# A change to a kernel

A Trainium2 kernel in raw Bass. Each change is traced through the code before it is run; then its result is given, and at the end why.

## The inputs

The reference program's inputs, by name, type and shape:

~~~text
L0_attn_x: float32 [8, 1024, 256]
L0_attn_Wq: float32 [16, 256, 16]
L0_attn_Wk: float32 [16, 256, 16]
L0_attn_Wv: float32 [16, 256, 16]
L0_ffn_Wg: float32 [256, 1024]
L0_ffn_bg: float32 [1024]
L0_ffn_Wu: float32 [256, 1024]
L0_ffn_bu: float32 [1024]
L0_ffn_Wd: float32 [1024, 256]
L0_ffn_bd: float32 [256]
L0_ffn_Wq: float32 [256, 512]
L0_ffn_keys: float32 [4, 64, 2, 64]
L0_ffn_down_embed: float32 [1024, 256]
L0_ffn_up_embed: float32 [1024, 256]
L1_attn_wq: float32 [128, 256]
L1_attn_wk: float32 [128, 256]
L1_attn_wv: float32 [128, 256]
L1_attn_wo: float32 [256, 128]
L1_ffn_Wm: float32 [256, 256]
L1_ffn_bm: float32 [256]
L1_ffn_expert_emb: float32 [32, 16]
L1_ffn_W1: float32 [16, 32, 128]
L1_ffn_b1: float32 [16, 128]
L1_ffn_W2: float32 [16, 128, 32]
L1_ffn_b2: float32 [16, 32]
L1_ffn_Wo: float32 [256, 256]
L1_ffn_bo: float32 [256]
~~~

## The kernel

This version passes the check below. Parts that the changes do not touch are left out, as marked.

~~~python
from contextlib import ExitStack
import numpy as np
import concourse.bass as bass
from concourse import mybir
F32 = mybir.dt.float32
BF16 = mybir.dt.bfloat16
F32R = mybir.dt.float32r
ALU = mybir.AluOpType
ACT = mybir.ActivationFunctionType
AX = mybir.AxisListType
P = 128
D = 256
DC = D // P
T = 1024
KT = T // P
BANK = 512
EPS = 1e-5
FAR = -1e30
# ... lines 19 to 21 left out
def tile_stats(nc, X, STATS, t):
    nc.vector.bn_stats(STATS[:, t, :], X[:, t, :])
def ln_scales(nc, STATS, MEAN, RS, tag, loads=None, consts=None):
    with ExitStack() as ctx:
# ... lines 26 to 28 left out
        with nc.Block() as block:
# ... lines 30 to 38 left out
            def _(dve):
                nc.vector.tensor_tensor(MEAN[:, :], STATS[:, :, 1], STATS[:, :, 4], ALU.add)
                nc.vector.tensor_tensor(DM, STATS[:, :, 1], STATS[:, :, 4], ALU.subtract)
                nc.vector.tensor_tensor(VE, STATS[:, :, 2], STATS[:, :, 5], ALU.add)
# ... lines 43 to 45 left out
                nc.vector.tensor_scalar(VE, VE, 1.0 / D, EPS, ALU.mult, ALU.add)
                dve.drain()
                nc.vector.scalar_tensor_tensor(out=VE, in0=DM, scalar=0.25, in1=VE,
                                               op0=ALU.mult, op1=ALU.add).then_inc(var_ready, 1)
# ... lines 50 to 57 left out
                nc.vector.tensor_scalar(R1, R1, -0.5, 1.5, ALU.mult, ALU.add)
# ... lines 59 to 64 left out
def causal_attention(nc, x, X, STATS, MEAN, RS, B, Wq, Wk, Wv, ident, identb):
    H, HS = Wq.shape[0], Wq.shape[2]
    HH = H // 2
    HV = HS + 1
    G = 4
    NPAIR = HH // 2
    PARTS_Q = (0, 0, 1)
    PARTS_K = (0, 1, 0)
    KR = len(PARTS_Q) * HS
    KW = 62
    KM = KW + 2
    SCALE = 1.0 / float(np.sqrt(D))
    NS = 2 * B
    MAXB = [((4, 0),), ((0, 0), (4, 1)), ((5, 0),), ((1, 0), (5, 1)), ((6, 0),), ((2, 0),), ((7, 0),), ((6, 1),),
            ((3, 0),), ((7, 1),)]
    GROUPS = [(g, c, kt) for g in range(2) for c in range(2) for kt in range(4 * (c + 1))]
    NG = len(GROUPS)
    NPT = 4
    LAG = 2
    def width(qt, kc):
        return min(BANK, (qt + 1) * P - kc * BANK)
    def first_query(c, kt):
        return max(kt * P - c * BANK, 0)
    def projections(n):
        return [("x", n, t) for t in range(KT) if n % 2 == 0] + [("p", n, u) for u in range(4)] if n < NS else []
    def value_units(n):
        return [("w", n, q) for q in range(2)] if n < NS else []
    def maxima(n, g):
        return [("m", n, g, pr, i, e) for i in range(len(MAXB)) for pr in range(2) for e in range(2)] if n < NS else []
    def share(u):
        return (BANK - first_query(*GROUPS[u[1] % NG][1:])) / BANK
# ... lines 96 to 103 left out
    def pair_load(pair):
        parts = MAXB[pair[0][4]]
        return 0.48 + len(parts) * width(*parts[0]) / BANK
    def step(n):
# ... lines 108 to 117 left out
        for units, at in ((ahead[:-4], turns), (ahead[-4:], projected), (value_units(n + 1), weighed)):
            first, last = at or (0, 0)
            spread += [(first + (last - first) * k / (len(units) - 1), unit) for k, unit in enumerate(units)]
# ... lines 121 to 154 left out
    ORDER += maxima(0, 0) + maxima(0, 1)[:6] + [("t", 0, 0)] + projections(1)[3:] + maxima(0, 1)[6:EARLY]
    for n in range(NS):
        ORDER += step(n)
    ORDER += [("v", NG * NS - 2), ("v", NG * NS - 1), ("o", 4 * NS - 1)]
    FRONT = [u for u in ORDER if u[0] in "xpwmto"]
    KF = {u: k for k, u in enumerate(FRONT)}
    BY_ACT = [u[0] in "xw" for u in FRONT]
    NFREE = [sum(BY_ACT[i] == BY_ACT[k] for i in range(k + 1)) for k in range(len(FRONT))]
    SPLITS = [u for u in FRONT if u[0] == "p"]
    MASKED = [i for i in range(NG * NS) if GROUPS[i % NG][2] // 4 == GROUPS[i % NG][1]]
    with ExitStack() as ctx:
        def sb(name, shape, dt=F32):
            return ctx.enter_context(nc.sbuf_tensor(name, shape, dt))
        def sem(name):
            return ctx.enter_context(nc.semaphore(name))
# ... lines 170 to 179 stand in the diff
        PC = sb("split_parts", [P, 3, 2, BANK], F32R)
        XN = sb("xn", [P, 2, D])
        M2 = sb("maxima", [P, HH, 2 * KT])
        NM = sb("row_max", [P, 2, G * KT])
        MP = sb("max_parts", [G * KT, 2, P], F32R)
        OS = sb("outT", [P, 2, BANK])
        RZ = sb("recip_sum", [P, 4, G])
        WS = [PT[:, 0, i, :].rearrange("p (c f h d) -> p c f d h", c=DC, f=2, h=HH) for i in range(2)]
        ON = OS[:, :, 0:4 * G * HS].rearrange("p a (t j d) -> p a t j d", t=4, j=G)
        F = [ctx.enter_context(nc.psum_tensor(f"front{i}", [P, BANK], F32)) for i in range(3)]
        ST = [ctx.enter_context(nc.psum_tensor(f"scoresT{i}", [P, 2, BANK], F32)) for i in range(2)]
        PV = ctx.enter_context(nc.psum_tensor("pv", [P, BANK], F32))
        stack_d = nc.dram_tensor("stack_scratch", [2, 2, KR, HH, T], F32).ap()
        max_d = nc.dram_tensor("max_scratch", [2, 2, 2, G * KT, P], F32).ap()
        x_in = sem("x0_in")
        later_in = [sem(f"x{b}_in") for b in range(1, B)]
        var_ready = sem("var_ready_a0")
        sd_ready = sem("sd_ready_a0")
        weights_in = sem("weights_in")
# ... lines 199 to 207 stand in the diff
        rounded = sem("rounded")
        masked = sem("masked")
        parts_stored = [sem(f"parts_stored{i}") for i in range(3)]
        stacks_in = [[sem(f"stacks_in{hf}{g}") for g in range(2)] for hf in range(2)]
        maxp_ready = sem("maxp_ready")
        maxp_stored = sem("maxp_stored")
        maxrows_in = [sem(f"maxrows_in{g}") for g in range(2)]
        rowmax_ready = sem("rowmax_ready")
        scores_ready = sem("scores_ready")
        probs_ready = sem("probs_ready")
        pv_done = sem("pv_done")
        out_ready = sem("out_ready")
        outs_added = sem("outs_added")
        STATS_AT = {3: 5, 4: 6, 5: 7}
        LN_AT = 4 * 6
        LN = [(0, KT), (KT, 5 * KT), (5 * KT, B * KT)]
        AHEAD = range(1, 5)
        LATER = range(5, B)
        def load_batch(queue, b, signal, parts=1):
            n = KT // parts
            for i in range(parts):
                queue.dma_start(X[:, KT * b + n * i:KT * b + n * (i + 1), :],
# ... lines 230 to 232 left out
        def _(sp):
            def store_parts(n, units=range(4)):
# ... lines 235 to 237 left out
                for u in units:
                    side, c = divmod(u, 2)
                    sp.wait_ge(freed[False], NFREE[KF["p", n, u]])
                    rows = stack_d[n % 2, side, :, :, c * BANK:(c + 1) * BANK].rearrange("(d s) h t -> s d h t", s=3)
                    for s, part in enumerate((PARTS_Q, PARTS_K)[side]):
                        sp.dma_start(rows[s], PC[:, (4 * n + u) % 3, part, :].bitcast(F32)).then_inc(parts_stored[(4 * n + u) % 3], 16)
            def load_stacks(n, g):
                hf = n % 2
# ... lines 246 to 250 left out
                for side, stack in enumerate((QS, KS)):
                    rows = stack_d[hf, side].rearrange("r (i e) t -> e r i t", e=2)
                    for e in range(2):
                        sp.dma_start(stack[64 * e:64 * e + KR, hf, 2 * g:2 * g + 2, :].bitcast(F32),
                                     rows[e, :, 2 * g:2 * g + 2]).then_inc(stacks_in[hf][g], 16)
            def row_maxima(n, g):
                hf = n % 2
                sp.wait_ge(maxp_ready, 2 * n + g + 1)
                sp.dma_start(max_d[hf, g].rearrange("s r t -> r s t"), MP[:, :, :].bitcast(F32)).then_inc(maxp_stored, 16)
                sp.wait_ge(maxp_stored, 16 * (2 * n + g + 1))
                rows = max_d[hf, g].rearrange("s (i e t) q -> e s i (t q)", i=2, e=2)
                for e in range(2):
                    sp.dma_start(QS[64 * e + KW:64 * e + KM, hf, 2 * g:2 * g + 2, :].bitcast(F32), rows[e])\
# ... lines 264 to 279 left out
            for n in range(NS):
                row_maxima(n, 1)
                if n + 2 < NS:
                    store_parts(n + 2)
                if n + 1 < NS:
                    row_maxima(n + 1, 0)
                if n + 2 < NS:
                    load_stacks(n + 2, 0)
                    load_stacks(n + 2, 1)
        @block.gpsimd
        def _(pool):
            def fill_rows(hf):
                for i, (stack, fill) in enumerate(((KS, 1.0), (QS, 0.0))):
                    for e in range(2):
                        nc.gpsimd.memset(stack[64 * e + 32:64 * e + 64, hf, :, :].bitcast(F32), fill).then_inc(rows_filled[hf], 1)
# ... lines 295 to 313 stand in the diff
                at = first_query(*GROUPS[i % NG][1:])
                tile = PT[:, i % NPT, :, at:at + P]
                nc.gpsimd.affine_select(out=tile, in_=tile, compare_op=ALU.is_ge, fill=0.0, base=0,
                                        pattern=[[0, G], [1, P]], channel_multiplier=-1).then_inc(masked, 1)
        @block.tensor
        def _(pe):
            def bank_free(k):
                if k >= 3:
                    pe.wait_ge(freed[BY_ACT[k - 3]], NFREE[k - 3])
            def turn_x(k, n, t):
                pe.wait_ge(xn_ready, KT * (n // 2) + t + 1)
                bank_free(k)
                for c in range(DC):
                    mm = nc.tensor.transpose(F[k % 3][:, c * P:(c + 1) * P], XN[:, t % 2, c * P:(c + 1) * P], ident[:, :])
                mm.then_inc(front_done, 1)
            def values(k, n, q):
                bank_free(k)
                hf = n % 2
                for t in range(4):
                    for c in range(DC):
                        mm = nc.tensor.matmul(F[k % 3][:, t * P:(t + 1) * P], XT[:, c, (4 * q + t) * P:(4 * q + t + 1) * P],
                                              wv[:, c, HH * hf:HH * (hf + 1), :], start=(c == 0), stop=(c == DC - 1))
                mm.then_inc(front_done, 1)
            def project(k, n, u):
                side, q = divmod(u, 2)
                hf = n % 2
                if u == 0 and hf == 0:
                    pe.wait_ge(freed[True], NFREE[KF["x", n, KT - 1]])
                if (n, u) == (0, 0):
                    pe.wait_ge(weights_turned, 2 * DC)
                bank_free(k)
                for c in range(DC):
                    mm = nc.tensor.matmul(F[k % 3][:, :], (wq, wk)[side][:, c, hf, :, :],
                                          XT[:, c, q * BANK:(q + 1) * BANK], start=(c == 0), stop=(c == DC - 1))
                mm.then_inc(front_done, 1)
            def score_rows(k, n, g, pr, i, e):
                hf, q = n % 2, 2 * g + pr
# ... lines 351 to 372 stand in the diff
                bank_free(k)
                nc.tensor.transpose(F[k % 3][0:G * KT, 0:P], NM[:, g, :], ident[:, :]).then_inc(front_done, 1)
            def turn_out(k, ph):
                pe.wait_ge(out_ready, ph + 1)
                bank_free(k)
                for t in range(4):
                    mm = nc.tensor.transpose(F[k % 3][:, t * P:(t + 1) * P], OS[:, ph % 2, t * P:(t + 1) * P], ident[:, :])
                mm.then_inc(front_done, 1)
            front = {"x": turn_x, "w": values, "p": project, "m": score_rows, "t": turn_maxima, "o": turn_out}
            def scores(i, pr):
                n, (g, c, kt) = i // NG, GROUPS[i % NG]
                hf, q = n % 2, 2 * g + pr
                if (c, kt, pr) == (0, 0, 0):
                    pe.wait_ge(maxrows_in[g], 16 * 2 * (n + 1))
                wait(pe, probs_ready, 2 * i + pr - 1)
                bank = ST[pr]
                at = first_query(c, kt)
                for e in range(2):
                    rows = slice(64 * e, 64 * e + KM)
                    mm = nc.tensor.matmul(bank[:, e, at:BANK], KS[rows, hf, q, kt * P:(kt + 1) * P],
                                          QS[rows, hf, q, c * BANK + at:(c + 1) * BANK], start=True, stop=True,
                                          tile_position=(64 * e, 0))
                mm.then_inc(scores_ready, 1)
            def weigh(i):
                n, (g, c, kt) = i // NG, GROUPS[i % NG]
                if i in MASKED:
                    pe.wait_ge(masked, MASKED.index(i) + 1)
                else:
                    pe.wait_ge(probs_ready, 2 * i + 2)
                if kt == 0:
# ... lines 403 to 409 stand in the diff
            for unit in ORDER:
                if unit[0] == "s":
                    scores(*unit[1:])
                elif unit[0] == "v":
                    weigh(*unit[1:])
                else:
                    front[unit[0]](KF[unit], *unit[1:])
        @block.scalar
        def _(act):
            def copy_out(ph):
                act.wait_ge(pv_done, NG * (ph // 4) + (4, 12, 16, 24)[ph % 4])
                if ph >= 2:
                    act.wait_ge(outs_added, ph - 1)
                nc.scalar.activation(OS[:, ph % 2, :], PV[:, :], ACT.Copy).then_inc(out_ready, 1)
            def turn_x(k, n, t):
                act.wait_ge(front_done, k + 1)
                nc.scalar.activation(XT[:, :, t * P:(t + 1) * P], F[k % 3][:, 0:D].rearrange("p (c t) -> p c t", c=DC),
                                     ACT.Copy).then_inc(freed[True], 1)
            def values(k, n, q):
                if q == 0 and n >= 2:
                    act.wait_ge(pv_done, NG * (n - 1))
# ... lines 431 to 437 stand in the diff
                at, uses = (4 * n + u) % 3, (4 * n + u) // 3
                wait(act, parts_stored[at], 16 * 3 * uses)
                act.wait_ge(front_done, k + 1)
                nc.scalar.activation(PC[:, at, 0, :], F[k % 3][:, :], ACT.Copy).then_inc(rounded, 1)
            def exponential(i, pr):
                g, c, kt = GROUPS[i % NG]
                at = first_query(c, kt)
                act.wait_ge(scores_ready, 2 * i + pr + 1)
                if pr == 0:
                    wait(act, pv_done, i - NPT + 1)
                nc.scalar.activation(PT[:, i % NPT, 2 * pr:2 * pr + 2, at:BANK], ST[pr][:, :, at:BANK], ACT.Exp,
                                     scale=SCALE).then_inc(probs_ready, 1)
                if pr == 1 and kt == 1 and i >= NG // 6:
                    if phase(i) - 1 == LN_AT + 1:
# ... lines 452 to 457 left out
            for w, dst in ((Wq, PT[:, 0, 0, :]), (Wk, PT[:, 0, 1, :]), (Wv, wv[:, :, :, :].rearrange("p c h d -> p (c h d)"))):
                for c in range(DC):
                    act.dma_start(dst.rearrange("p (c h d) -> p c h d", c=DC, h=H)[:, c], w[:, c * P:(c + 1) * P, :].rearrange("h p d -> p h d"))\
# ... lines 461 to 466 left out
            front = {"x": turn_x, "w": values, "p": project}
# ... lines 468 to 476 left out
        def _(dve):
            def stats(b):
                dve.wait_ge(later_in[b - 1] if b else x_in, 16 if b else 32)
                for t in range(KT):
                    tile_stats(nc, X, STATS, KT * b + t)
            def ln_begin(i):
# ... lines 483 to 486 left out
                nc.vector.tensor_tensor(M, S[:, :, 1], S[:, :, 4], ALU.add)
                nc.vector.tensor_tensor(dm, S[:, :, 1], S[:, :, 4], ALU.subtract)
                nc.vector.tensor_tensor(ve, S[:, :, 2], S[:, :, 5], ALU.add)
# ... lines 490 to 492 left out
                nc.vector.tensor_scalar(ve, ve, 1.0 / D, EPS, ALU.mult, ALU.add)
                dve.drain()
                nc.vector.scalar_tensor_tensor(out=ve, in0=dm, scalar=0.25, in1=ve, op0=ALU.mult, op1=ALU.add)\
                  .then_inc(var_ready, 1)
            def ln_end(i):
# ... lines 498 to 508 left out
                nc.vector.tensor_scalar(r1, r1, -0.5, 1.5, ALU.mult, ALU.add)
# ... lines 510 to 512 left out
            nc.vector.memset(M2[:, :, :], -3e38)
# ... lines 514 to 516 left out
            def norm(b, t):
                at = KT * b + t
                nc.vector.tensor_scalar(XN[:, t % 2, :], X[:, at, :], MEAN[:, at:at + 1], RS[:, at:at + 1],
                                        ALU.subtract, ALU.mult).then_inc(xn_ready, 1)
            def turn_x(k, n, t):
                if t == 0:
                    norm(n // 2, 0)
                    norm(n // 2, 1)
                if t + 2 < KT:
                    dve.wait_ge(front_done, k + 1)
                    norm(n // 2, t + 2)
            def project(k, n, u):
                dve.wait_ge(rounded, SPLITS.index(("p", n, u)) + 1)
                at = (4 * n + u) % 3
                nc.vector.tensor_tensor(PC[:, at, 1, :], F[k % 3][:, :], PC[:, at, 0, :].bitcast(F32), ALU.subtract)\
                  .then_inc(freed[False], 1)
            def row_max(k, n, g, pr, i, e):
# ... lines 534 to 543 stand in the diff
                    nc.vector.tensor_tensor(NM[:, g, :].rearrange("p (h t) -> p h t", h=G), both[:, :, :, 0],
                                            both[:, :, :, 1], ALU.max).then_inc(rowmax_ready, 1)
            def turn_maxima(k, n, g):
                wait(dve, maxp_stored, 16 * (2 * n + g))
                dve.wait_ge(front_done, k + 1)
                turned = F[k % 3][0:G * KT, 0:P]
                nc.vector.tensor_scalar(MP[:, 0, :], turned, -1.0, None, ALU.mult)
                dve.drain()
                nc.vector.scalar_tensor_tensor(out=MP[:, 1, :], in0=turned, scalar=-1.0, in1=MP[:, 0, :].bitcast(F32),
                                               op0=ALU.mult, op1=ALU.subtract).then_inc(freed[False], 1)
                dve.drain()
                dve.sem_inc(maxp_ready, 1)
            def add_out(k, ph):
                n, g, c = ph // 4, ph // 2 % 2, ph % 2
                b, hf = divmod(n, 2)
                dve.wait_ge(front_done, k + 1)
                o = F[k % 3][:, :].rearrange("p (t j e) -> p t j e", t=4, j=G)
                nc.vector.reciprocal(RZ[:, :, :], o[:, :, :, HS])
                dve.drain()
                nc.vector.tensor_tensor(ON[:, ph % 2], o[:, :, :, 0:HS], RZ[:, :, :].unsqueeze(3).to_broadcast([P, 4, G, HS]),
                                        ALU.mult).then_inc(freed[False], 1)
                dve.drain()
                cols = slice((hf * HH + g * G) * HS, (hf * HH + (g + 1) * G) * HS)
                tiles = slice(KT * b + 4 * c, KT * b + 4 * c + 4)
                nc.vector.tensor_tensor(X[:, tiles, cols], X[:, tiles, cols],
                                        ON[:, ph % 2].rearrange("p t j d -> p t (j d)"), ALU.add).then_inc(outs_added, 1)
                if (hf, g) == (1, 1):
                    dve.drain()
                    for t in range(4):
                        tile_stats(nc, X, STATS, KT * b + 4 * c + t)
# ... lines 574 to 589 left out
def expert_weights(nc, WQ, KY, DN, loaded, MT, DT, WQT, KB, ident, later_loads):
    NK, _, H, KD = KY.shape
# ... lines 592 to 594 left out
    with ExitStack() as ctx:
        PS = [ctx.enter_context(nc.psum_tensor(f"prep{i}", [P, BANK], F32)) for i in range(4)]
# ... lines 597 to 600 left out
        with nc.Block() as block:
# ... lines 602 to 605 left out
            def _(pe):
                def bank(n):
# ... lines 608 to 612 left out
                for s, r in PAIRS:
                    ps = bank(n)
# ... lines 615 to 619 left out
                for s, r in PAIRS:
                    nc.tensor.transpose(bank(n)[:, 0:NK],
# ... lines 622 to 624 left out
                for b in range(NB):
                    ps = bank(n)
# ... lines 627 to 631 left out
                for c in range(DC):
                    ps = bank(n)
                    for i, (s, r) in enumerate(PAIRS):
# ... lines 635 to 679 left out
def expert_ffn(nc, X, STATS, MEAN, RS, B, Wg, bg, Wu, bu, Wd, bd, Wq, keys, down, up, ident):
    H, NK, _, KD = keys.shape
# ... lines 682 to 687 left out
    TM = TT * P
    NM = B * KT // TT
    TOPK = 8
    ND = NB + FB
    with ExitStack() as ctx:
        def sb(name, shape, dt=F32):
            return ctx.enter_context(nc.sbuf_tensor(name, shape, dt))
        def sem(name):
            return ctx.enter_context(nc.semaphore(name))
# ... lines 697 to 709 left out
        S = sb("expert_weight", [P, TT, NE])
# ... lines 711 to 718 left out
        SUM = sb("weight_sum", [P, TT])
# ... lines 720 to 745 left out
        def later_loads(sp):
            for dst, src in moves:
                sp.dma_start(dst, src, allow_slow_non_contiguous=True).then_inc(weights_in, 16)
        ln_scales(nc, STATS, MEAN, RS, "f0", loads)
        expert_weights(nc, WQ, KY, DN, prep_in, MT, DT, WQT, KB, ident, later_loads)
        R = [ctx.enter_context(nc.psum_tensor(f"dense{i}", [P, BANK], F32)) for i in range(4)]
        E = [ctx.enter_context(nc.psum_tensor(f"pair_exp{i}", [P, NE], F32)) for i in range(2)]
        biased = sem("biased")
        xn_ready = sem("xn0_ready")
        front_done = sem("front0_done")
# ... lines 756 to 787 left out
        def _(pe):
            def turn_xn(bank, m, t):
                pe.wait_ge(xn_ready, TT * m + t + 1)
                for c in range(DC):
                    mm = nc.tensor.transpose(bank[:, c * P:(c + 1) * P], XN[:, t % 2, c * P:(c + 1) * P], ident[:, :])
                mm.then_inc(front_done, 1)
            def similarities(bank, m, t):
                pe.wait_ge(front_free, front_at(m, 0, t))
                for c in range(DC):
                    mm = nc.tensor.matmul(bank[:, :], XT[:, m % 2, c, t * P:(t + 1) * P], MT[:, c, :],
                                          start=(c == 0), stop=(c == DC - 1))
                mm.then_inc(front_done, 1)
            def turn_weights(bank, m, t, a):
                pe.wait_ge(s_ready, m + 1)
                for e in range(4):
                    mm = nc.tensor.transpose(bank[:, e * P:(e + 1) * P],
# ... lines 804 to 886 left out
        def _(pool):
            def pair_sums(m):
                for t in range(TT):
                    pool.wait_ge(front_free, front_at(m, 1, t))
                    for h in range(H):
# ... lines 892 to 895 left out
                        nc.gpsimd.tensor_tensor(A[:, h, :].rearrange("p (i j) -> p i j", i=NR),
                                                SM[:, m % 2, t, 0, h, 0:NR].unsqueeze(2).to_broadcast([P, NR, NK]),
                                                SM[:, m % 2, t, 1, h, :].unsqueeze(1).to_broadcast([P, NR, NK]),
                                                ALU.add).then_inc(a_ready, 1)
            def add_bias(m):
                pool.wait_ge(xn_ready, TT * (m + 1))
                xs = X[:, TT * m:TT * (m + 1), :]
                nc.gpsimd.tensor_tensor(xs, xs, bdr[:, :].unsqueeze(1).to_broadcast([P, TT, D]), ALU.add).then_inc(biased, 1)
# ... lines 904 to 910 left out
        def _(act):
            def copy_front(bank, m, kind, t):
                act.wait_ge(front_done, front_at(m, kind, t))
                if kind == 0:
                    nc.scalar.activation(XT[:, m % 2, :, t * P:(t + 1) * P],
                                         bank[:, 0:D].rearrange("p (c t) -> p c t", c=DC), ACT.Copy)\
                      .then_inc(front_free, 1)
                else:
# ... lines 919 to 921 left out
                    nc.scalar.activation(SM[:, m % 2, t, :, :, :], bank[:, :], ACT.Copy).then_inc(front_free, 1)
# ... lines 923 to 934 left out
            def exp_pairs(m, t, h):
                T = TT * m + t
# ... lines 937 to 945 left out
                if h == 1:
# ... lines 947 to 949 left out
                    nc.scalar.activation(S[:, t, :], E[0][:, :], ACT.Copy, scale=RZ[:, H * t:H * t + 1])\
# ... lines 951 to 967 left out
            for m in range(NM):
                units = ring(m)
                for t in range(TT):
                    if m + 1 < NM:
                        exps(m + 1, t)
                    for j, (kind, n, tile, _) in enumerate(units):
# ... lines 974 to 978 left out
        def _(dve):
            def norm(m, t):
# ... lines 981 to 984 left out
                at = TT * m + t
                nc.vector.tensor_scalar(XN[:, t % 2, :], X[:, at, :], MEAN[:, at:at + 1], RS[:, at:at + 1],
# ... lines 987 to 993 left out
            def candidates(m):
                dve.drain()
                shape = [P, TT * H, TOPK, TOPK]
                nc.vector.tensor_tensor(C[:, :, :, :], TOP[:, 0, :, :].unsqueeze(3).to_broadcast(shape),
                                        TOP[:, 1, :, :].unsqueeze(2).to_broadcast(shape), ALU.add)
# ... lines 999 to 1008 left out
            def hidden(m, f):
                dve.wait_ge(u_done, FB * m + f + 1)
                dve.wait_ge(dg_free, ND * m + NB + f + 1)
                nc.vector.scalar_tensor_tensor(out=HT[:, f, :], in0=R[2 + f % 2][:, :], scalar=buc[:, f:f + 1],
                                               in1=GS[:, f % 2, :], op0=ALU.add, op1=ALU.mult).then_inc(h_done, 1)
            def top_sum(m):
                dve.wait_ge(e8_ready, m + 1)
                nc.vector.tensor_reduce(RZ[:, :], E8[:, :, :], AX.X, ALU.add)
# ... lines 1017 to 1019 left out
            def mask(m, t, h):
                T = TT * m + t
                dve.wait_ge(e_ready, H * T + h + 1)
                nc.vector.scalar_tensor_tensor(out=E[h % 2][:, :], in0=A[:, h, :],
                                               scalar=T8[:, H * t + h, TOPK - 1:TOPK], in1=E[h % 2][:, :],
                                               op0=ALU.is_ge, op1=ALU.mult).then_inc(masked, 1)
            def sum_up(m, t, h):
                T = TT * m + t
# ... lines 1028 to 1032 left out
                nc.vector.scalar_tensor_tensor(out=S[:, t, :], in0=E[h % 2][:, :], scalar=RZ[:, H * t + h:H * t + h + 1],
                                               in1=S[:, t, :], op0=ALU.mult, op1=ALU.add,
                                               accum_out=SUM[:, t:t + 1] if h == H - 1 else None).then_inc(summed, 1)
# ... lines 1036 to 1042 left out
            def rest_to_last(m):
                dve.drain()
                nc.vector.tensor_scalar(SUM[:, :], SUM[:, :], -1.0, float(H), ALU.mult, ALU.add)
                dve.drain()
                nc.vector.tensor_tensor(S[:, :, NE - 1], S[:, :, NE - 1], SUM[:, :], ALU.add).then_inc(s_ready, 1)
# ... lines 1048 to 1054 left out
            def add(m, t):
# ... lines 1056 to 1058 left out
                nc.vector.tensor_tensor(X[:, TT * m + t, :], X[:, TT * m + t, :], R[2 + t % 2][:, 0:D], ALU.add)\
# ... lines 1060 to 1074 left out
            def second_half(m):
# ... lines 1076 to 1078 left out
                for t in range(TT):
# ... lines 1080 to 1082 left out
                    if t:
                        add(m, t - 1)
# ... lines 1085 to 1091 left out
                add(m, TT - 1)
                dve.drain()
                for t in range(TT):
                    tile_stats(nc, X, STATS, TT * m + t)
# ... lines 1096 to 1131 left out
def rotary_attention(nc, X, STATS, MEAN, RS, B, Wq, Wk, Wv, Wo, cos_d, sin_d, ident, later):
    HD = Wq.shape[0]
    half = HD // 2
    NT = B * KT
    GROUPS = [(4 * g, 4) for g in range(NT // 4 - 1)] + [(NT - 4, 2), (NT - 2, 1), (NT - 1, 1)]
    GROUP_OF = [g for g, (_, size) in enumerate(GROUPS) for _ in range(size)]
    PV_AT = {start + size + 1: g for g, (start, size) in enumerate(GROUPS)}
# ... lines 1139 to 1144 left out
    def front_units(n):
        b, t = divmod(n, KT)
# ... lines 1147 to 1161 left out
    PLACE = {unit: j for j, unit in enumerate(RING)}
    with ExitStack() as ctx:
        def sb(name, shape, dt=F32):
            return ctx.enter_context(nc.sbuf_tensor(name, shape, dt))
        def sem(name):
            return ctx.enter_context(nc.semaphore(name))
        RAW = sb("w_raw", [P, 4, D])
        WT = sb("w_turned", [P, 3, DC, HD])
        WOT = sb("woT", [HD, D])
# ... lines 1171 to 1175 left out
        RC = sb("rot_cos_part", [HD, 2, BANK])
        SW = sb("swapped_part", [HD, 2, BANK])
        V = sb("values1", [P, 2, KT, HD])
        PQ = sb("probs", [P, 2, T])
        PT = sb("probsT1", [P, 2, KT, 4 * P])
        OT = sb("outT1", [HD, 2, 4 * P])
        NMX = sb("neg_max1", [P, 2])
        ZS = sb("row_sum", [P, KT])
        RZ = sb("recip_sum1", [P, KT])
        W1R = sb("w1_raw", [P, later.E, later.I])
        R = [ctx.enter_context(nc.psum_tensor(f"ring1_{i}", [P, BANK], F32)) for i in range(3)]
        SC = [ctx.enter_context(nc.psum_tensor(f"scores1_{i}", [P, T], F32)) for i in range(2)]
        OP = ctx.enter_context(nc.psum_tensor("pv1", [P, BANK], F32))
# ... lines 1189 to 1212 left out
        def loads(sp):
            for i, w in enumerate((Wq, Wk, Wv)):
# ... lines 1215 to 1236 left out
        def _(pe):
            def freed(unit):
# ... lines 1239 to 1252 left out
            def turn_x(unit):
                _, b, i = unit
                freed(unit)
# ... lines 1256 to 1261 left out
            def project(unit):
                kind, b, i = unit
                freed(unit)
                pe.wait_ge(xt_ready, x_count(b, 2 * i + 1))
                for c in range(DC):
                    mm = nc.tensor.matmul(bank_of(unit)[:, :], WT[:, SIDES.index(kind), c, :],
                                          XT[:, c, i * BANK:(i + 1) * BANK], start=(c == 0), stop=(c == DC - 1))
                mm.then_inc(r_done, 1)
            def values(unit):
                _, b, i = unit
                freed(unit)
# ... lines 1273 to 1279 left out
            def front(unit):
                if unit[0] == "x":
                    turn_x(unit)
                elif unit[0] == "v":
                    values(unit)
                else:
                    project(unit)
            def scores(n):
                b, t = divmod(n, KT)
                pe.wait_ge(rope_ready, r_count("q", b, t // 4))
                wait(pe, exp_done, n - 1)
                for q in range(2):
                    pe.wait_ge(rope_ready, r_count("k", b, q))
                    mm = nc.tensor.matmul(SC[n % 2][:, q * BANK:(q + 1) * BANK], QK[:, 0, b % 2, t * P:(t + 1) * P],
                                          QK[:, 1, b % 2, q * BANK:(q + 1) * BANK], start=True, stop=True)
                mm.then_inc(scores_done, 1)
            def turn_probs(unit):
                _, n, i = unit
                freed(unit)
# ... lines 1299 to 1303 left out
            def weighted_values(g):
                start, size = GROUPS[g]
                b = start // KT
# ... lines 1307 to 1309 left out
                for k in range(KT):
                    mm = nc.tensor.matmul(OP[:, 0:size * P], V[:, b % 2, k, :], PT[:, g % 2, k, 0:size * P],
                                          start=(k == 0), stop=(k == KT - 1))
                mm.then_inc(pv_done, 1)
            def out_projection(unit):
                _, start, size = unit
                g = GROUP_OF[start]
                freed(unit)
                pe.wait_ge(ot_ready, g + 1)
                for i in range(size):
                    at = start + i - GROUPS[g][0]
                    mm = nc.tensor.matmul(bank_of(unit)[:, i * D:(i + 1) * D], OT[:, g % 2, at * P:(at + 1) * P],
# ... lines 1322 to 1343 left out
        def _(pool):
            def rotate(kind, b, i):
                n = r_count(kind, b, i)
                tok = slice(i * BANK, (i + 1) * BANK)
# ... lines 1348 to 1351 left out
                nc.gpsimd.tensor_tensor(QK[:, SIDES.index(kind), b % 2, tok], RC[:, n % 2, :], SW[:, n % 2, :], ALU.add)\
# ... lines 1353 to 1363 left out
        def _(act):
            def swap(kind, b, i):
                n = r_count(kind, b, i)
                bank = bank_of((kind, b, i))
                act.wait_ge(rc_ready, n)
                wait(act, rope_ready, n - 2)
                nc.scalar.activation(SW[0:half, n % 2, :], bank[half:HD, :], ACT.Copy).then_inc(sw_ready, 1)
                nc.scalar.activation(SW[half:HD, n % 2, :], bank[0:half, :], ACT.Copy).then_inc(sw_ready, 1)
            def exps(n):
                act.wait_ge(max_ready, n + 1)
                wait(act, t_done, 2 * (n - 1))
                nc.scalar.activation(PQ[:, n % 2, :], SC[n % 2][:, :], ACT.Exp, bias=NMX[:, n % 2:n % 2 + 1],
                                     accum_out=ZS[:, n % KT:n % KT + 1]).then_inc(exp_done, 1)
            def keep_turned(unit):
                _, n, i = unit
                g = GROUP_OF[n]
                at = n - GROUPS[g][0]
                act.wait_ge(t_done, 2 * n + i + 1)
                wait(act, pv_done, g - 1)
                nc.scalar.activation(PT[:, g % 2, 4 * i:4 * i + 4, at * P:(at + 1) * P],
# ... lines 1384 to 1404 left out
        def _(dve):
            def turn_weights(i):
                dve.wait_ge(w_done, i + 1)
                src = R[i % 2][:, 0:D]
                if i < 2:
                    nc.vector.tensor_copy(WT[:, i, :, 0:half], src.rearrange("p (c h two) -> p c h two", c=DC, two=2)[:, :, :, 0])
                    nc.vector.tensor_copy(WT[:, i, :, half:HD], src.rearrange("p (c h two) -> p c h two", c=DC, two=2)[:, :, :, 1])\
                      .then_inc(w_ready, 1)
                else:
                    dst = WT[:, 2, :, :] if i == 2 else WOT[:, :].rearrange("p (c h) -> p c h", c=DC)
                    nc.vector.tensor_copy(dst, src.rearrange("p (c h) -> p c h", c=DC)).then_inc(w_ready, 1)
            def norm(b, i):
                wait(dve, x_done, x_count(b, i) - 2)
                for k in range(2):
                    at = KT * b + 2 * i + k
                    op = nc.vector.tensor_scalar(XN[:, i % 2, k, :], X[:, at, :], MEAN[:, at:at + 1], RS[:, at:at + 1],
                                                 ALU.subtract, ALU.mult)
                op.then_inc(xn_ready, 1)
            def norms_ahead(n):
                b, t = divmod(n + 1, KT)
# ... lines 1425 to 1432 left out
            def cosine(kind, b, i):
# ... lines 1434 to 1436 left out
                nc.vector.tensor_tensor(RC[:, n % 2, :], bank_of((kind, b, i))[:, :], COS[:, i * BANK:(i + 1) * BANK],
                                        ALU.mult).then_inc(rc_ready, 1)
            def keep_values(b, i):
                dve.wait_ge(v_done, v_count(b, i))
                nc.vector.tensor_copy(V[:, b % 2, 4 * i:4 * i + 4, :],
# ... lines 1442 to 1449 left out
            def row_max(n):
                dve.wait_ge(scores_done, n + 1)
                nc.vector.tensor_reduce(NMX[:, n % 2:n % 2 + 1], SC[n % 2][:, :], AX.X, ALU.max, negate=True)\
                  .then_inc(max_ready, 1)
            def add(unit):
                _, start, size = unit
                z = slice(start % KT, start % KT + size)
# ... lines 1457 to 1460 left out
                for i in range(size):
                    n = start + i
                    nc.vector.scalar_tensor_tensor(out=X[:, n, :], in0=bank_of(unit)[:, i * D:(i + 1) * D],
                                                   scalar=RZ[:, n % KT:n % KT + 1], in1=X[:, n, :],
                                                   op0=ALU.mult, op1=ALU.add).then_inc(x_added, 1)
            def stats(unit):
                _, start, size = unit
                for n in range(start, start + size):
                    dve.wait_ge(x_added, n + 1)
                    tile_stats(nc, X, STATS, n)
# ... lines 1471 to 1481 left out
            for n in range(STEPS):
                if n < NT:
                    row_max(n)
                for unit in y_units(n):
                    add(unit)
# ... lines 1487 to 1494 left out
class MixtureWeights:
    def __init__(self, nc, ctx, Wm, bm, emb, W1, b1, W2, b2, Wo, bo):
        def sb(name, shape, dt=F32):
            return ctx.enter_context(nc.sbuf_tensor(name, shape, dt))
        self.nc = nc
        self.HD, self.E = emb.shape
        self.I = W1.shape[2]
        self.G = P // self.HD
# ... lines 1503 to 1507 left out
        self.embd = sb("emb_diag", [P, self.G, self.E])
# ... lines 1509 to 1517 left out
    def load(self, sp, raw):
# ... lines 1519 to 1525 left out
        for j in range(self.G):
            row = slice(self.HD * j, self.HD * (j + 1))
# ... lines 1528 to 1531 left out
        for dst, src in moves:
            sp.dma_start(dst, src, allow_slow_non_contiguous=True).then_inc(self.weights_in, 16)
    def split(self, dve, raw):
        low = slice(2 * self.HD, 4 * self.HD)
# ... lines 1536 to 1539 left out
def mixture_ffn(nc, X, STATS, MEAN, RS, B, weights, out, ident):
    HD, E, I, G = weights.HD, weights.E, weights.I, weights.G
    HC = D // P
    H = G * HC
    TT = 4
    TM = TT * P
    NM = B * KT // TT
# ... lines 1547 to 1550 left out
    NG = NU // GE
    with ExitStack() as ctx:
        def sb(name, shape, dt=F32):
            return ctx.enter_context(nc.sbuf_tensor(name, shape, dt))
        def sem(name):
            return ctx.enter_context(nc.semaphore(name))
# ... lines 1557 to 1562 left out
        HS = sb("slice_stack", [P, 2, H, TM], F32R)
# ... lines 1564 to 1574 left out
        CM = sb("combined", [P, 2, HC, TM])
# ... lines 1576 to 1579 left out
        gate_d = nc.dram_tensor("gate_scratch", [2, P, TM], F32).ap()
# ... lines 1581 to 1614 left out
        def _(sp):
# ... lines 1616 to 1619 left out
            def load_slices(m, par, c, s):
                sp.wait_ge(slices_stored[c], 16 * (m + 1))
                sp.dma_start(HS[HD * s:HD * (s + 1), par, G * c:G * (c + 1), :].bitcast(F32),
# ... lines 1623 to 1628 left out
            def spread(m, par, q):
# ... lines 1630 to 1632 left out
                rows = gate_d[par].rearrange("(c j e) t -> c j e t", c=HC, e=E)
                for j in range(G):
                    sp.dma_start(GS[HD * j:HD * (j + 1), q % GGROUPS, :, :],
                                 rows[hc, j, e:e + GE].unsqueeze(0).to_broadcast([HD, GE, TM]))\
# ... lines 1637 to 1656 left out
            for t in range(TT):
                sp.wait_ge(misc_free, before(NM - 1) + TT + t + 2)
                sp.dma_start(tiles_out[:, TT * (NM - 1) + t, :], X[:, TT * (NM - 1) + t, :]).then_inc(stored, 16)
            sp.wait_ge(stored, 16 * (NM - 1 + TT))
        @block.tensor
        def _(pe):
# ... lines 1663 to 1675 left out
            def logits(m, _, k):
                pe.wait_ge(misc_free, k + 1)
                for t in range(TT):
                    for h in range(HC):
                        mm = nc.tensor.matmul(MB[:, t * P + h * G * E:t * P + (h + 1) * G * E],
# ... lines 1681 to 1688 left out
            def output(m, par, t, k):
# ... lines 1690 to 1692 left out
                for h in range(HC):
                    mm = nc.tensor.matmul(MB[:, 0:D], CM[:, par, h, t * P:(t + 1) * P], wo[:, h, :],
                                          start=(h == 0), stop=(h == HC - 1))
                mm.then_inc(misc_done, 1)
            def hidden(m, par, u, first):
                hc, e = divmod(u, E)
                for p in range(2):
# ... lines 1700 to 1705 left out
                    for j in range(2):
                        mm = nc.tensor.matmul(HP[k % HPB][:, j, :], w1s[:, e, :], HS[:, par, G * hc + 2 * p + j, :],
                                              start=True, stop=True)
                    mm.then_inc(a_done, 1)
            def expert_out(m, u):
# ... lines 1711 to 1714 left out
                for j in range(G):
                    mm = nc.tensor.matmul(OP[HD * j:HD * (j + 1), :], w2[:, e, :],
                                          GH[:, (2 * u + j // 2) % 4, j % 2, :], start=True, stop=True,
                                          tile_position=(0, HD * j))
# ... lines 1719 to 1749 left out
        def _(pool):
            pool.sem_inc(y_added, 1)
            def sum_up(m, par):
                pool.wait_ge(xn_ready, TT * (m + 1))
                xs = X[:, TT * m:TT * (m + 1), :]
                nc.gpsimd.tensor_tensor(xs, xs, bor[:, :].unsqueeze(1).to_broadcast([P, TT, D]), ALU.add)\
                  .then_inc(biased, 1)
                for u in range(NU):
# ... lines 1758 to 1763 left out
                    else:
                        nc.gpsimd.tensor_tensor(CM[:, par, hc, :], CM[:, par, hc, :], Y[:, u % 2, :], ALU.add)\
# ... lines 1766 to 1769 left out
        def _(act):
# ... lines 1771 to 1773 left out
            def one_block(m, first, last):
                for u in range(NU):
# ... lines 1776 to 1783 left out
                    if u == OUT_STORE_AT and not first:
                        act.wait_ge(misc_free, before(m) + (0 if last else FPB - 1) + TT + 1)
                        act.dma_start(tiles_out[:, TT * (m - 1):TT * m, :], X[:, TT * (m - 1):TT * m, :])\
# ... lines 1787 to 1791 left out
        def _(dve):
            dve.sem_inc(misc_free, 1)
            dve.sem_inc(y_ready, 1)
            def norm(m, half, _):
                for t in range(2 * half, 2 * half + 2):
                    nc.vector.tensor_scalar(XN[:, t, :], X[:, TT * m + t, :], MEAN[:, TT * m + t:TT * m + t + 1],
# ... lines 1798 to 1802 left out
            def project(m, h, k):
                dve.wait_ge(misc_done, k + 1)
                wait(dve, slices_stored[h], 16 * m)
                nc.vector.tensor_scalar(HX[:, h, :], MB[:, :], bmc[:, h:h + 1], None, ALU.add)
                nc.vector.tensor_scalar(PCH[:, h, 0, :], MB[:, :], bmc[:, h:h + 1], None, ALU.add)\
# ... lines 1808 to 1815 left out
            def maxima(m, half, _):
                dve.drain()
                for t in range(2 * half, 2 * half + 2):
# ... lines 1819 to 1822 left out
            def less_max(m, _, __):
# ... lines 1824 to 1827 left out
                nc.vector.tensor_tensor(flat(MK[:, :, :, :]), ls, m8[:, :, 1:2].to_broadcast([P, TT * H, E]), ALU.is_ge)
            def recip(m, _, __):
                dve.wait_ge(ex_ready, m + 1)
                nc.vector.tensor_reduce(RZ[:, :, :], EX[:, :, :, :], AX.X, ALU.add)
# ... lines 1832 to 1845 left out
            def output(m, t, k):
# ... lines 1847 to 1849 left out
                nc.vector.tensor_tensor(X[:, TT * m + t, :], X[:, TT * m + t, :], MB[:, 0:D], ALU.add)\
                  .then_inc(misc_free, 1)
            def gate_unit(m, par, u):
# ... lines 1853 to 1856 left out
                if i == 0:
                    dve.wait_ge(gate_in[q % GGROUPS], 16 * G * (NG // GGROUPS * m + q // GGROUPS + 1))
                if e:
                    wait(dve, y_added, n)
                nc.vector.scalar_tensor_tensor(out=Y[:, u % 2, :] if e else CM[:, par, hc, :], in0=OP[:, :],
                                               scalar=b2c[:, e:e + 1], in1=GS[:, q % GGROUPS, i, :], op0=ALU.add,
# ... lines 1863 to 1889 left out
def make_idents(nc, ident, identb):
    with ExitStack() as ctx:
        zeroed = ctx.enter_context(nc.semaphore("ident_zeroed"))
        made = ctx.enter_context(nc.semaphore("ident_made"))
        with nc.Block() as block:
            @block.gpsimd
            def _(pool):
# ... lines 1897 to 1899 left out
                for m in (ident, identb):
                    nc.gpsimd.affine_select(out=m[:, :], in_=m[:, :], compare_op=ALU.not_equal, fill=1.0,
                                            base=0, pattern=[[-1, P]], channel_multiplier=1).then_inc(made, 1)
                pool.wait_ge(made, 2)
def program(nc, a, out):
    B = a["L0_attn_x"].shape[0]
    NT = B * KT
    with ExitStack() as ctx:
        X = ctx.enter_context(nc.sbuf_tensor("x_tiles", [P, NT, D], F32))
# ... lines 1909 to 1914 left out
        causal_attention(nc, a["L0_attn_x"], X, STATS, MEAN, RS, B, a["L0_attn_Wq"], a["L0_attn_Wk"],
                         a["L0_attn_Wv"], ident, identb)
        expert_ffn(nc, X, STATS, MEAN, RS, B, *(a["L0_ffn_" + n] for n in (
# ... lines 1918 to 1920 left out
        rotary_attention(nc, X, STATS, MEAN, RS, B, *(a["L1_attn_" + n] for n in ("wq", "wk", "wv", "wo")),
                         a["rotation_cos"], a["rotation_sin"], ident, later)
        mixture_ffn(nc, X, STATS, MEAN, RS, B, later, out, ident)
# ... lines 1924 to 1941 left out
    shape = inputs["L0_attn_x"].shape
# ... lines 1943 to 1949 left out
~~~

## The check

Each version is built for the chip and then run in the instruction-level simulator with its race detector on. The run must end, and the outputs must be finite and agree with the reference within bounds. A version can fail by a data race, a semaphore race, a deadlock, NaN or inf, wrong values, a read of memory that it has not written, or a refusal by the build. The simulator fills memory that was never written with NaN and refuses most reads of bytes that still belong to an earlier tile.

## Change 1, to the kernel above

~~~diff
--- before.py
+++ after.py
@@ -170,10 +170,9 @@
         wq = sb("wq_sb", [P, DC, 2, HS, HH])
         wk = sb("wk_sb", [P, DC, 2, HS, HH])
         wv = sb("wv_sb", [P, DC, H, HS])
-        IH = sb("ident_halves", [P, 2, P], BF16)
-        MH = sb("mask_halves", [P, P], BF16)
+        CM = sb("causal_mask", [P, BANK], BF16)
         XT = sb("xnT", [P, DC, T])
-        V = sb("values", [P, 2, KT, HH * HV + 32 - HV])
+        V = sb("values", [P, 2, KT * HH * HV + 32 - HV])
         QS = sb("q_stack", [P, 2, NPAIR, T], F32R)
         KS = sb("k_stack", [P, 2, NPAIR, T], F32R)
         PT = sb("probsT", [P, NPT, G, BANK])
@@ -199,9 +198,8 @@
         weights_turned = sem("weights_turned")
         values_filled = sem("values_filled")
         rows_filled = [sem(f"rows_filled{hf}") for hf in range(2)]
-        masks_zeroed = sem("masks_zeroed")
-        masks_made = sem("masks_made")
-        halves_copied = sem("halves_copied")
+        mask_zeroed = sem("mask_zeroed")
+        mask_made = sem("mask_made")
         xn_ready = sem("xn_ready")
         front_done = sem("front_done")
         freed = {False: sem("front_free"), True: sem("front_free_act")}
@@ -295,19 +293,13 @@
                     pool.wait_ge(rows_filled[hf], 2 * i + 2)
             fill_rows(0)
             pool.wait_ge(xn_ready, KT)
-            nc.gpsimd.memset(V[:, :, :, :], 1.0).then_inc(values_filled, 1)
-            nc.gpsimd.memset(IH[:, :, :], 0.0).then_inc(masks_zeroed, 1)
-            nc.gpsimd.memset(MH[:, :], 0.0).then_inc(masks_zeroed, 1)
-            pool.wait_ge(masks_zeroed, 2)
-            nc.gpsimd.affine_select(out=MH[:, :], in_=MH[:, :], compare_op=ALU.is_ge, fill=FAR,
-                                    base=0, pattern=[[-1, P]], channel_multiplier=1).then_inc(masks_made, 1)
-            for h in range(2):
-                nc.gpsimd.affine_select(out=IH[:, h, :], in_=IH[:, h, :], compare_op=ALU.not_equal, fill=1.0,
-                                        base=64 * h, pattern=[[-1, P]], channel_multiplier=1).then_inc(masks_made, 1)
+            nc.gpsimd.memset(V[:, :, :], 1.0).then_inc(values_filled, 1)
+            nc.gpsimd.memset(CM[:, :], 0.0).then_inc(mask_zeroed, 1)
+            pool.wait_ge(mask_zeroed, 1)
+            nc.gpsimd.affine_select(out=CM[:, BANK - P:BANK], in_=CM[:, BANK - P:BANK], compare_op=ALU.is_ge, fill=FAR,
+                                    base=0, pattern=[[-1, P]], channel_multiplier=1).then_inc(mask_made, 1)
             pool.wait_ge(values_filled, 1)
-            pool.wait_ge(masks_made, 3)
-            pool.dma_start(MH[64:P, :], MH[0:64, :]).then_inc(halves_copied, 16)
-            pool.dma_start(IH[64:P, :, :], IH[0:64, :, :]).then_inc(halves_copied, 16)
+            pool.wait_ge(mask_made, 1)
             fill_rows(1)
             for i in MASKED:
                 pool.wait_ge(probs_ready, 2 * i + 2)
@@ -351,22 +343,12 @@
                 rows = slice(64 * e, 64 * e + KW)
                 if (pr, i, e) == (0, 0, 0):
                     pe.wait_ge(stacks_in[hf][g], 16 * 4 * (n // 2 + 1))
-                if (n, g, pr, i, e) == (0, 0, 0, 0, 0):
-                    pe.wait_ge(halves_copied, 32)
                 bank_free(k)
                 w = width(*MAXB[i][0])
-                half = slice(64 * e, 64 * (e + 1))
                 for a, (qt, kc) in enumerate(MAXB[i]):
-                    diag = kc == qt // 4
-                    at = (a + 1) * w
-                    mm = nc.tensor.matmul(F[k % 3][:, a * w:at], QS[rows, hf, q, qt * P:(qt + 1) * P],
-                                          KS[rows, hf, q, kc * BANK:kc * BANK + w], start=True, stop=not diag,
+                    mm = nc.tensor.matmul(F[k % 3][:, a * w:(a + 1) * w], QS[rows, hf, q, qt * P:(qt + 1) * P],
+                                          KS[rows, hf, q, kc * BANK:kc * BANK + w], start=True, stop=True,
                                           tile_position=(64 * e, 0))
-                    if diag:
-                        nc.tensor.matmul(F[k % 3][:, at - P:at], IH[half, 0, :], MH[half, :], start=False, stop=False,
-                                         tile_position=(64 * e, 0))
-                        mm = nc.tensor.matmul(F[k % 3][:, at - 64:at], IH[half, 1, :], MH[half, 0:64], start=False,
-                                              stop=True, tile_position=(64 * e, 0))
                 mm.then_inc(front_done, 1)
             def turn_maxima(k, n, g):
                 pe.wait_ge(rowmax_ready, 2 * n + g + 1)
@@ -403,7 +385,7 @@
                     wait(pe, out_ready, phase(i))
                 at = first_query(c, kt)
                 for j in range(G):
-                    mm = nc.tensor.matmul(PV[32 * j:32 * (j + 1), at:BANK], V[:, n % 2, kt, (G * g + j) * HV:(G * g + j) * HV + 32],
+                    mm = nc.tensor.matmul(PV[32 * j:32 * (j + 1), at:BANK], V[:, n % 2, (HH * kt + G * g + j) * HV:(HH * kt + G * g + j) * HV + 32],
                                           PT[:, i % NPT, j, at:BANK], start=(kt == 0), stop=(kt == 4 * c + 3),
                                           tile_position=(0, 32 * j))
                 mm.then_inc(pv_done, 1)
@@ -431,7 +413,7 @@
                 if n < 2 and q == 0:
                     act.wait_ge(values_filled, 1)
                 act.wait_ge(front_done, k + 1)
-                nc.scalar.activation(V[:, n % 2, 4 * q:4 * q + 4, 0:HH * HV].rearrange("p t (h d) -> p t h d", h=HH)[:, :, :, 0:HS],
+                nc.scalar.activation(V[:, n % 2, 4 * q * HH * HV:4 * (q + 1) * HH * HV].rearrange("p (t h d) -> p t h d", t=4, h=HH)[:, :, :, 0:HS],
                                      F[k % 3][:, :].rearrange("p (t h d) -> p t h d", t=4, h=HH), ACT.Copy)\
                   .then_inc(freed[True], 1)
             def project(k, n, u):
@@ -534,10 +516,17 @@
                 h = G * g + 2 * pr + e
                 w, parts = width(*MAXB[i][0]), len(MAXB[i])
                 dve.wait_ge(front_done, k + 1)
-                at = [2 * qt + kc for qt, kc in MAXB[i]]
-                dst = M2[:, h, at[0]:at[-1] + 1:max(at[-1] - at[0], 1)]
-                nc.vector.tensor_reduce(dst, F[k % 3][:, 0:parts * w].rearrange("p (a k) -> p a k", a=parts), AX.X, ALU.max)\
-                  .then_inc(freed[False], 1)
+                if (n, g, pr, i, e) == (0, 0, 0, 0, 0):
+                    dve.wait_ge(mask_made, 1)
+                for a, (qt, kc) in enumerate(MAXB[i]):
+                    dst = M2[:, h, 2 * qt + kc:2 * qt + kc + 1]
+                    bank = F[k % 3][:, a * w:(a + 1) * w]
+                    if kc == qt // 4:
+                        op = nc.vector.tensor_tensor_reduce(out=bank, in0=bank, in1=CM[:, BANK - w:BANK], scale=1.0,
+                                                            scalar=-3e38, op0=ALU.add, op1=ALU.max, accum_out=dst)
+                    else:
+                        op = nc.vector.tensor_reduce(dst, bank, AX.X, ALU.max)
+                op.then_inc(freed[False], 1)
                 if (pr, i, e) == (1, len(MAXB) - 1, 1):
                     dve.drain()
                     both = M2[:, G * g:G * (g + 1), :].rearrange("p h (t c) -> p h t c", c=2)
~~~

### Trace

1. The diff in order.
 - SBUF tensors: `ident_halves` and `mask_halves` go. `CM` "causal_mask" [P, 512] bf16 comes. `V` becomes flat, [P, 2, KT*HH*HV+32-HV].
 - Semaphores: `masks_zeroed`, `masks_made` and `halves_copied` become `mask_zeroed` and `mask_made`.
 - Pool: memset of `V` with the new rank; memset of `CM`; one `affine_select` on its last 128 columns; two DMAs removed.
 - PE `score_rows`: wait on `halves_copied` removed, two mask matmuls removed, `stop=True` throughout. Banks `F[k % 3]`.
 - PE `weigh`: `V` index flattened.
 - ACT `values`: destination flattened.
 - DVE `row_max`: one op per part, `tensor_tensor_reduce` on diagonal parts, and a wait on `mask_made`.

2. Sizes. `values` fills `F[:, t*P:(t+1)*P]` from HH heads of HS, so HH*HS = 128. GROUPS has g in 0..1 with G=4, so HH=8, HS=16, HV=17 and KR=48. Old `V`: 2*8*(136+15)*4 = 9664 bytes. New `V`: 2*(1088+15)*4 = 8824 bytes. The masks were 512+256 = 768 bytes, and `CM` takes 1024. The total shrinks, so space raises no question.

3. Bounds of the flat `V`. The `weigh` slice starts at (8*kt+4g+j)*17 and is 32 wide. First: 0..32. Middle, kt=3, g=1, j=3: 31*17=527..559. Last, kt=7, g=1, j=3: 63*17=1071..1103, and the row has 1103 elements. It ends exactly at the edge.

4. Layout agreement. ACT writes `V[:, n % 2, 4*q*136:4*(q+1)*136]`: q=0 gives 0..544, q=1 gives 544..1088. Each is viewed as t=4, h=8, d=17, of which 0:16 is written. Element (t,h) of half q starts at (8*(4q+t)+h)*17, which is what `weigh` uses. Column 16 of each head keeps the 1.0 from the memset, so the row sum survives. The source shape 4x8x16 matches.

5. Does the slice now read bytes being written? Before, head 7 of a kt ran into that kt's own padding. Now kt=3, head 7 reads 544..559: head 0 of kt=4 (544..559 includes 15 value columns), written by `values(n, 1)`. `weigh` has no direct wait on that write. Its waits are `probs_ready` or `masked`, and Pool waits `probs_ready` before the latter, so it is ordered after whatever ACT did before `exponential(i, 1)`. ScalarE is strict FIFO by the Trainium skill's PSUM page. GROUPS puts g=0, c=1 (index 4 to 11, kt up to 7) before g=1, c=0, kt=3 (index 15). Index 8 (g=0, kt=4) already needs `values(n, 1)`, so the write precedes index 15. Closed for read after write.

6. The reverse direction: `values(n+2, 0)` waits `pv_done` for NG*(n+1), all of step n's weighing, and `values(n+2, 1)` follows it on ACT. The wider reads lie inside those matmuls, so they are covered. The other half of `V` is a separate index.

7. Are the junk rows harmful? Columns 17..31 of a slice give PV rows 32j+17..32j+31, which `turn_out` transposes. For head 7 these now hold products of real values instead of ones. For j<3 they always held the neighbour head. `add_out` reads only `0:HS` and `HS`. The bytes 1088..1103 are covered by `memset(V[:, :, :], 1.0)`, and ACT waits `values_filled` before the first values for n=0 and n=1. Finite and initialised.

8. The mask's contents. `CM` is zeroed; Pool waits `mask_zeroed >= 1`; then columns 384..511 keep 0 where p - j >= 0 and take -1e30 otherwise. The matmul puts the query (QS, stationary) on the partitions and the key on the columns, so key j > query p is masked. Correct side.

9. Does `CM[:, BANK - w:BANK]` place it right for every entry? Diagonal parts: (0,0) w=128, (4,1) w=128; (1,0) and (5,1) w=256; (2,0) and (6,1) w=384; (3,0) and (7,1) w=512. The shared `w` comes from part 0, and the second parts have equal width. In each case the last 128 columns are the diagonal tile. (4,0) to (7,0) take the plain reduce at w=512. The M2 column 2*qt+kc matches the old stride (0 and 9, for example). Slots with qt<4, kc=1 still hold -3e38.

10. Visibility and deadlock. DVE waits `mask_made >= 1` at (0,0,0,0,0), which is the first `m` unit in ORDER, so all later uses follow. The only increment is the one `affine_select`; Pool's own wait for 1 is met by the same one. Pool reaches it after `xn_ready >= 8`. The eight norms are issued through x units t=0..5 of n=0, ahead of the projections and stacks that an `m` unit needs. No circle. The DMA copies fed only the removed PE operands, and no printed line still names `IH`, `MH` or `halves_copied`.

11. The new instruction's operands: in0 is PSUM fp32 and in1 is SBUF bf16, so only one tensor input is from PSUM, as the Trainium skill's PSUM page asks. The output is fp32 to PSUM, a 4-byte write. All start at partition 0. In-place with PSUM also occurs in `mask`, so exact overlap is used elsewhere. Accumulator output goes to fp32 `M2`. Reduction: max from -3e38 over scale*(bank+mask), the intended maximum. Whether the builder accepts this call's argument names is not shown; no printed line uses this instruction.

12. Bank handover. With two parts, only the last `op` increments `freed[False]`. PE reuses the bank three front units later, after that increment. VectorE is strict FIFO by the same skill page, and the first op is earlier in the same queue; one increment per unit keeps NFREE right. Does the second part's `start=True` damage the first? It clears has_written bits, not data, and the first group is already finished. `front_done` sits on the last matmul, and matmuls complete in order. The DVE in-place write meets no PE access, since PE is gated by `bank_free`.

13. M2 readers: `dve.drain()` stands before `both` is read, so the accumulator outputs are settled. The next step's writes follow that read on the same engine, with other work between. Closed.

14. Weighing: no certain fault on any schedule. The riskiest new access is the read of 544..559 at kt=3, closed by the g-outermost GROUPS order with ACT's queue and `probs_ready`. The remaining doubt is builder or simulator acceptance of `tensor_tensor_reduce` with mixed dtypes and in-place PSUM. The forecast is a pass.

Verdict before the run: it passes the check (chance of passing: 82 in 100).

### Result

The version passed the check. It also gave the right result on a Trainium2 chip.

## Why change 1 passed

A near version failed with a data race:

~~~text
RaceCondition: Single-core race (core 0)
WRITE(masked_scores) without proper synchronization with prior op WRITE(masked_scores) which is DVE instruction #85, but this WRITE is only synchronized with DVE instructions through #82.
[cut]
~~~

From that version to this one:

~~~diff
--- before.py
+++ after.py
@@ -172,5 +172,4 @@
         wv = sb("wv_sb", [P, DC, H, HS])
         CM = sb("causal_mask", [P, BANK], BF16)
-        MS = sb("masked_scores", [P, BANK], BF16)
         XT = sb("xnT", [P, DC, T])
         V = sb("values", [P, 2, KT * HH * HV + 32 - HV])
@@ -524,5 +523,5 @@
                     bank = F[k % 3][:, a * w:(a + 1) * w]
                     if kc == qt // 4:
-                        op = nc.vector.tensor_tensor_reduce(out=MS[:, 0:w], in0=bank, in1=CM[:, BANK - w:BANK], scale=1.0,
+                        op = nc.vector.tensor_tensor_reduce(out=bank, in0=bank, in1=CM[:, BANK - w:BANK], scale=1.0,
                                                             scalar=-3e38, op0=ALU.add, op1=ALU.max, accum_out=dst)
                     else:
~~~

The easiest place to break was where `tensor_tensor_reduce` puts its full-width result. Here it is `out=bank`, a slice of `F[k % 3]`. Before unit k, PE runs `bank_free(k)`, which waits for unit k-3 to be freed. PE then writes the bank and raises `front_done`, and DVE waits `front_done, k + 1`. That chain orders DVE's write after any earlier DVE write to that bank, which is at least three units back. Inside one unit, two masked parts, as in `((0, 0), (4, 1))`, write disjoint columns `a * w:(a + 1) * w`. Each `dst` is its own column of `M2`.

The near version sent every masked result to `MS[:, 0:w]`. Between the two parts of one unit no drain or wait stood; between two `m` units that follow one another in a group stood only the wait on `front_done`, which vouches for the unit three before and not for the one just before. The message says the `masked_scores` write was ordered only "through #82", not after #85. The lag fits the three-bank chain; which unit each number belongs to is likely, not printed. The rule comes from the message: the checker wants two writes of the same bytes ordered even when VectorE makes both. The Trainium skill warns of same-engine read-after-write on VectorE. Nothing printed reads `MS`, so harm on a chip is not run.

The trace in hindsight. The forecast was right. Step 12 came nearest: `bank_free` and `front_done` guard the in-place write. It weighed only DVE against PE and never asked what orders one DVE output against the next, which is the near version's fault. Step 14 ranked the `V` overlap riskiest instead; recounted, that overlap is sound (527 to 558 at kt=3, index 15 against index 8).

Steps 5 and 10 lean on left-out lines of `ORDER`. Step 13 closes the next step's `M2` writes on "with other work between", which is a guess. The pass settles the builder's acceptance of `tensor_tensor_reduce` with a bf16 mask and an in-place PSUM output, and the chip run gave the right result too.

To carry over. When a reduction gains a full-width output that nobody reads, check what orders each write of it after the engine's previous write to the same bytes. A bank handed over by semaphores between the two writes has that order; a single shared scratch tensor does not, unless a drain or a wait that covers the earlier write stands between them.
